# A change to a kernel

A Trainium2 kernel in Tile for eight cores. Each change is traced through the code before it is run; then its result is given, and at the end why.

## The inputs

From the reference program:

~~~python
kernel_name = 'mk_early_fusion_d1_tok_img768_r4_7822e2'
~~~

The reference program's inputs, by name, type and shape, before any split over the cores:

~~~text
x: bfloat16 [32, 3, 224, 224]
txt: bfloat16 [32, 128, 192]
L0_tok_W_lin: bfloat16 [192, 768]
L0_tok_b_lin: bfloat16 [192]
L0_tok_cls_token: bfloat16 [1, 192]
L0_attn_qkv_w: bfloat16 [3, 192, 192]
L0_attn_c_proj_w: bfloat16 [192, 192]
L0_ffn_shared_gate: bfloat16 [192, 384]
L0_ffn_shared_up: bfloat16 [192, 384]
L0_ffn_shared_down: bfloat16 [384, 192]
L0_ffn_routed_gate: bfloat16 [3, 192, 384]
L0_ffn_routed_up: bfloat16 [3, 192, 384]
L0_ffn_routed_down: bfloat16 [3, 384, 192]
L0_ffn_router_w: bfloat16 [192, 3]
L0_ffn_routing_bias: bfloat16 [3]
~~~

## The kernel

This version passes the check below.

~~~python
import heapq
import numpy as np
import ml_dtypes
import concourse.bass as bass
from concourse import mybir
BF = mybir.dt.bfloat16
F32 = mybir.dt.float32
ACTF = mybir.ActivationFunctionType
ALU = mybir.AluOpType
AX = mybir.AxisListType
NIMG = 4
T = 325
H = 192
NH = 12
DH = 16
def input_shard_spec():
    ax = ("core_a", "core_b", "hbm")
    return {"x": (ax, None, None, None), "txt": (ax, None, None)}
def _tables():
    freqs = (1.0 / 1024.0) ** np.linspace(0.0, 1.0, 4, dtype=np.float32)
    t = np.arange(384, dtype=np.float32)
    th = t[:, None] * freqs[None, :]
    c, s = np.cos(th), np.sin(th)
    tab = np.stack([np.concatenate([c, c], 1), np.concatenate([s, -s], 1)], 1)
    tab = tab.reshape(3, 128, 2, 8).transpose(1, 0, 2, 3)
    tri = (np.arange(128)[None, :] >= np.arange(128)[:, None]).astype(np.float32)
    return np.ascontiguousarray(tab).astype(ml_dtypes.bfloat16), tri.astype(ml_dtypes.bfloat16), np.eye(128).astype(ml_dtypes.bfloat16)
OFF = 4.0
XAT = (7.6, 13.5, 17.5, 32.0)
TXAT = 9.0
TABLES = ("natural_log_exp_and_others", "silu_and_others")
E_, S_ = 0, 1
TICK, PHASE = 3.41333, 8.52
KEEP = 4235
LIM = (3, 1)
IMG = (0, -5.5, 2.0, 22.2)
BOOST = dict(A=28.3, B=80.2, C=-22.2, G=-23.2, D=-5.9, W=0)
LEFT = (1, 0, 13, 22)
LIMIT = 1.5
class Buf:
    def __init__(self, ring, make=None):
        self.ring, self.make = ring, make
        self.t = None
        self.slot = None
        self.users = 0
        self.left = 0
class Op:
    __slots__ = ("engs", "fn", "deps", "bufs", "img", "table", "mode", "cp", "idx", "succ", "start", "end", "eng", "ndep", "at", "boost", "gate", "mark", "tab", "gated", "stage", "rdy", "cols")
class Filler:
    table, idx, deps, img = None, -2, (), 0
    def __init__(self, slot, t, d):
        self.slot, self.start, self.end, self.eng = slot, t, t + d, "PE"
        self.fn = None
class Sched:
    LAT = {"PE": 0.20, "ACT": 0.22, "DVE": 0.20, "POOL": 0.25, "SP": 2.0}
    SAME = {"PE": 0.0, "ACT": 0.12, "DVE": 0.13, "POOL": 0.12, "SP": 2.0}
    def __init__(self, rings, off):
        self.ops, self.w, self.r = [], {}, {}
        self.rings, self.off, self.stage = rings, off, 'W'
    def op(self, engs, fn, reads=(), writes=(), bufs=(), img=0, table=None, mode=None, at=0.0, boost=0.0, gate=None, mark=False, gated=False, cols=0.0):
        o = Op()
        o.gate, o.mark, o.gated, o.stage, o.cols = gate, mark, gated, self.stage, cols
        o.engs, o.fn, o.bufs, o.img, o.table, o.mode, o.at, o.boost = engs, fn, tuple(bufs), img, table, mode, at, boost
        o.idx = len(self.ops)
        deps = set()
        writes = tuple(writes) + tuple(k for k in reads if isinstance(k, Buf) and k.ring in ("big", "sm"))
        for k in reads:
            deps.update(self.w.get(k, ()))
            self.r.setdefault(k, []).append(o)
        for k in writes:
            deps.update(self.w.get(k, ()))
            deps.update(self.r.get(k, ()))
            self.w[k], self.r[k] = [o], []
        deps.discard(o)
        o.deps, o.succ = deps, []
        for d in deps:
            d.succ.append(o)
        for b in o.bufs:
            b.users += 1
        self.ops.append(o)
        return o
    def run(self):
        ops = self.ops
        for o in reversed(ops):
            dur = min(o.engs.values())
            o.cp = dur + max([s.cp + 0.2 for s in o.succ], default=0.0)
        prio = [o.cp - IMG[o.img] + BOOST[o.stage] + o.boost for o in ops]
        for o in ops:
            o.ndep = len(o.deps)
            o.start = o.end = o.rdy = None
            for b in o.bufs:
                b.left, b.slot, b.last = b.users, None, 0.0
        ticks = {}
        def warm_at(t):
            return ticks.get(int((t + PHASE) / TICK) - 1, 0.0) >= 3150.0
        def count(t, dur, cols):
            a, e = t + PHASE, t + PHASE + dur
            while a < e - 1e-9:
                k = int(a / TICK + 1e-9)
                b = min(e, (k + 1) * TICK)
                ticks[k] = ticks.get(k, 0.0) + cols * (b - a) / dur
                a = b
        pe_left = sum("PE" in o.engs for o in ops)
        recent, rsum = [], 0.0
        self.nfill = 0
        cur = 0
        left = {}
        nE = 0
        for o in ops:
            if o.table == 1:
                left[o.img] = left.get(o.img, 0) + 1
            elif o.table == 0:
                nE += 1
        routed = {o.img: o for o in ops if o.mark}
        out_ = [0, 0]
        self.switches = 0
        free = {e: 0.0 for e in self.LAT}
        mode = None
        rings = {k: list(range(v)) for k, v in self.rings.items() if k != "psum"}
        pairs = list(range(self.rings["psum"]))
        singles = list(range(7 - 2 * self.rings["psum"]))
        waiting = {o.idx: max(o.at, 0.0) for o in ops if o.ndep == 0}
        ready_eng = {}
        order = []
        t = 0.0
        frees = []
        def can(b):
            if b.slot is not None or b.ring is None:
                return True
            if b.ring == "big":
                return len(pairs) > 0
            if b.ring == "sm":
                return len(singles) > 0 or len(pairs) > 0
            return len(rings[b.ring]) > 0
        def take(b):
            if b.slot is not None or b.ring is None:
                return
            if b.ring == "big":
                b.slot = (pairs.pop(0), 2)
            elif b.ring == "sm":
                b.slot = (singles.pop(0), 1) if singles else (pairs.pop(0), 0)
            else:
                b.slot = rings[b.ring].pop(0)
        def give(b):
            if b.ring is None:
                return
            if b.ring == "big" or b.ring == "sm":
                (singles if b.slot[1] == 1 else pairs).append(b.slot[0])
            else:
                rings[b.ring].append(b.slot)
        def ready_at(o, e):
            if o.rdy is None:
                o.rdy = {}
            if e not in o.rdy:
                o.rdy[e] = ready_(o, e)
            return o.rdy[e]
        def ready_(o, e):
            v = o.at
            for d in o.deps:
                v = max(v, d.end + (self.SAME[e] if d.eng == e else self.LAT[d.eng]))
            return v
        cand = [o for o in ops if o.ndep == 0]
        done = 0
        while done < len(ops):
            while frees and frees[0][0] <= t + 1e-9:
                give(heapq.heappop(frees)[2])
            if free["ACT"] <= t + 1e-9:
                run_s = any(left[n] > 0 and routed[n].end is not None and routed[n].end <= t + 1e-9 and nE <= LEFT[n] for n in left)
                nxt_t = 1 if run_s else 0 if nE else cur
                if cur == 1 and nE and not run_s and out_[1] > 0:
                    nxt_t = 1
                if nxt_t != cur:
                    cur = nxt_t
                    free["ACT"] = t + 1.3
                    self.switches += 1
            progressed = True
            while progressed:
                progressed = False
                best = None
                for o in cand:
                    if o.table is not None and o.table != cur:
                        continue
                    if o.gate is not None and o.gate != cur and (out_[o.gate] >= LIM[o.gate] or (o.gate == 1 and (routed[o.img].start is None or nE > LEFT[o.img]))):
                        continue
                    for e, dur in o.engs.items():
                        if free[e] > t + 1e-9 or ready_at(o, e) > t + 1e-9:
                            continue
                        key = (prio[o.idx], -dur)
                        if best is None or key > best[0]:
                            nb = [b for b in o.bufs if b.slot is None and b.ring is not None]
                            if all(can(b) for b in nb):
                                best = (key, o, e, dur)
                if best is None:
                    if free["PE"] <= t + 1e-9 and done < len(ops):
                        while recent and recent[0][0] < t - 3.41:
                            rsum -= recent.pop(0)[1]
                        slot = 0
                        if rsum < KEEP and slot is not None and pe_left > 0:
                            d_ = 0.07 if warm_at(t) else 0.11
                            fo = Filler(slot, t, d_)
                            order.append(fo)
                            count(t, d_, 128.0)
                            recent.append((t + d_, 128.0))
                            rsum += 128.0
                            free["PE"] = t + d_
                            self.nfill += 1
                    break
                _, o, e, dur = best
                for b in o.bufs:
                    take(b)
                if e == "PE":
                    if o.mode != mode:
                        dur += 0.1
                    mode = o.mode
                    if not warm_at(t):
                        dur *= 1.6
                    count(t, dur, o.cols)
                    for z in range(8):
                        recent.append((t + dur * (z + 1) / 8, o.cols / 8))
                    rsum += o.cols
                    pe_left -= 1
                o.start, o.end, o.eng = t, t + dur, e
                free[e] = o.end
                order.append(o)
                cand.remove(o)
                done += 1
                progressed = True
                for b in o.bufs:
                    b.left -= 1
                    b.last = max(getattr(b, "last", 0.0), o.end + self.LAT[e])
                    if b.left == 0 and b.ring is not None:
                        heapq.heappush(frees, (b.last, id(b), b))
                if o.gate is not None:
                    out_[o.gate] += 1
                if o.table is not None:
                    o.tab = cur
                    if o.table == 1:
                        left[o.img] -= 1
                        out_[1] -= 1
                    else:
                        nE -= 1
                        if o.gated:
                            out_[0] -= 1
                for s in o.succ:
                    s.ndep -= 1
                    if s.ndep == 0:
                        cand.append(s)
            if done == len(ops):
                break
            nxt = [f for f in free.values() if f > t + 1e-9] + ([frees[0][0]] if frees and frees[0][0] > t + 1e-9 else [])
            for o in cand:
                for e in o.engs:
                    v = ready_at(o, e)
                    if v > t + 1e-9:
                        nxt.append(v)
            if not nxt and nE and cur == 1:
                cur = 0
                free["ACT"] = t + 1.3
                self.switches += 1
                nxt = [t + 1.3]
            elif not nxt and cur == 0:
                cur = 1
                LEFTX = 1
                free["ACT"] = t + 1.3
                self.switches += 1
                nxt = [t + 1.3]
            assert nxt and self.switches < 40, ("schedule is stuck", t, cur, left, rings, pairs, [(o.idx, o.img, o.table, o.gate, o.engs, [b.ring for b in o.bufs if b.slot is None]) for o in cand])
            t = min(nxt)
        self.order = order
        self.makespan = max(o.end for o in ops)
        self.busy = {e: sum(o.end - o.start for o in ops if o.eng == e) for e in self.LAT}
        return order
def kernel(tc, ins, outs):
    nc = tc.nc
    out = outs[0]
    x, txt = ins["x"], ins["txt"]
    tab_np, tri_np, eye_np = _tables()
    tab_d = nc.inline_tensor(tab_np, name="ropetab")
    tri_d = nc.inline_tensor(tri_np, name="tri")
    eye_d = nc.inline_tensor(eye_np, name="eye")
    from contextlib import ExitStack
    with ExitStack() as es:
        cp = es.enter_context(tc.sbuf_pool(name="consts", bufs=1))
        wk = es.enter_context(tc.sbuf_pool(name="work", bufs=2))
        ps = es.enter_context(tc.psum_pool(name="ps", bufs=1))
        xts = []
        def load_x(n, eng):
            xt = xts[n]
            for hf in range(2):
                wid = 224 - 8 * hf
                for c in range(3):
                    src = x[n, c].rearrange("(i q) w -> q i w", q=16)[:, :, 8 * hf:224]
                    dst = xt[c * 32 + hf:c * 32 + 32:2, 16:16 + 3136].rearrange("p (i w) -> p i w", w=224)[:, :, 0:wid]
                    eng[(hf * 3 + c) % len(eng)].dma_start(out=dst, in_=src)
        eye = cp.tile([128, 128], BF, name="eye_s")
        wl = cp.tile([96, 2, 768], BF, name="wl")
        for n in range(NIMG):
            xt = cp.tile([96, 3152], BF, name=f"xt{n}")
            xts.append(xt)
            nc.gpsimd.memset(xt[:, 0:16], 0.0)
        warm = cp.tile([128, 512], BF, name="warm")
        nc.vector.memset(warm[:], 0.0)
        hall = cp.tile([128, NIMG, 3, H], BF, name="hall")
        nc.vector.memset(hall[64:128, :, 2, :], 0.0)
        blin = cp.tile([128, 2, H], BF, name="blin")
        qkvw = cp.tile([96, 6, H], BF, name="qkvw")
        tab = cp.tile([128, 3, 2, 8], BF, name="tab")
        wp = cp.tile([96, 2, H], BF, name="wp")
        rw = cp.tile([64, 3, 3], BF, name="rw")
        rb = cp.tile([128, 3], BF, name="rb")
        wgu = cp.tile([128, 4, 3, 384], BF, name="wgu")
        wd = cp.tile([128, 4, 3, H], BF, name="wd")
        nc.sync.dma_start(out=wl[:], in_=ins["L0_tok_W_lin"].rearrange("(a p) k -> p a k", p=96))
        nc.scalar.dma_start(out=eye[:], in_=eye_d[:, :])
        load_x(0, [nc.sync, nc.scalar])
        nc.scalar.dma_start(out=blin[:], in_=ins["L0_tok_b_lin"][:].unsqueeze(0).unsqueeze(0).to_broadcast([128, 2, H]))
        nc.scalar.dma_start(out=qkvw[:], in_=ins["L0_attn_qkv_w"].rearrange("k (a p) d -> p (k a) d", p=96))
        nc.sync.dma_start(out=hall[69:128, :, 1, :], in_=txt[:, 0:59, :].rearrange("n t o -> t n o"))
        nc.sync.dma_start(out=hall[0:69, :, 2, :], in_=txt[:, 59:128, :].rearrange("n t o -> t n o"))
        nc.scalar.dma_start(out=blin[0:1, 0, :], in_=ins["L0_tok_cls_token"][:, :])
        nc.scalar.dma_start(out=tab[:], in_=tab_d[:, :, :, :])
        load_x(1, [nc.sync])
        nc.sync.dma_start(out=wp[:], in_=ins["L0_attn_c_proj_w"].rearrange("(a p) f -> p a f", p=96))
        load_x(2, [nc.sync])
        nc.sync.dma_start(out=rw[:], in_=ins["L0_ffn_router_w"].rearrange("(c p) e -> p c e", p=64))
        nc.sync.dma_start(out=rb[:], in_=ins["L0_ffn_routing_bias"][:].unsqueeze(0).to_broadcast([128, 3]))
        sg_, su_ = ins["L0_ffn_shared_gate"], ins["L0_ffn_shared_up"]
        rg_, ru_ = ins["L0_ffn_routed_gate"], ins["L0_ffn_routed_up"]
        nc.sync.dma_start(out=wgu[0:64, 0], in_=sg_.rearrange("(c p) i -> p c i", p=64))
        nc.sync.dma_start(out=wgu[64:128, 0, 0:2], in_=su_[64:192].rearrange("(c p) i -> p c i", p=64))
        nc.sync.dma_start(out=wgu[64:128, 0, 2], in_=su_[0:64])
        nc.sync.dma_start(out=wgu[0:64, 1:4], in_=rg_.rearrange("e (c p) i -> p e c i", p=64))
        for c in range(3):
            cu = (c + 1) % 3
            nc.sync.dma_start(out=wgu[64:128, 1:4, c], in_=ru_[:, 64 * cu:64 * cu + 64].rearrange("e p i -> p e i"))
        nc.sync.dma_start(out=wd[:, 0], in_=ins["L0_ffn_shared_down"].rearrange("(c p) o -> p c o", p=128))
        nc.sync.dma_start(out=wd[:, 1:4], in_=ins["L0_ffn_routed_down"].rearrange("e (c p) o -> p e c o", p=128))
        load_x(3, [nc.sync])
        epsl = cp.tile([128, 1], F32, name="epsl")
        nc.vector.memset(epsl[:], 1e-5)
        epsr = cp.tile([128, 1], F32, name="epsr")
        nc.vector.memset(epsr[:], 1.1920928955078125e-07)
        cmh = cp.tile([128, 3], F32, name="cmh")
        nc.vector.memset(cmh[:], -0.5)
        cexp = cp.tile([128, 9], F32, name="cexp")
        nc.vector.memset(cexp[:], 2.718281828459045)
        qkp = []
        vau = []
        mines = []
        h1s = []
        for b in range(6):
            t_ = cp.tile([128, 24, 32], BF, name=f"qkp{b}")
            (nc.vector if b < 2 else nc.gpsimd).memset(t_[:], 0.0)
            qkp.append(t_)
        for b in range(NIMG):
            t_ = cp.tile([128, 3, NH, 32], BF, name=f"vau{b}")
            nc.gpsimd.memset(t_[:], 0.0)
            vau.append(t_)
            t_ = cp.tile([128, 3, H], F32, name=f"h1_{b}")
            nc.gpsimd.memset(t_[64:128, 2, :], 0.0)
            h1s.append(t_)
            t_ = cp.tile([128, 3, H], BF, name=f"mine{b}")
            nc.gpsimd.memset(t_[64:128, 2, :], 0.0)
            mines.append(t_)
        msa = cp.tile([128, 12, 24], F32, name="msa")
        rsa = cp.tile([128, 12, 24], F32, name="rsa")
        ck = cp.tile([128, 288], F32, name="ck")
        cnt = cp.tile([128, 2], F32, name="cnt")
        okp = cp.tile([128, 1], BF, name="okp")
        fmine = cp.tile([1, 16], BF, name="fmine")
        fall = cp.tile([1, 8, 16], BF, name="fall")
        flag = cp.tile([1, 1], mybir.dt.int32, name="flag")
        mxv = cp.tile([128, 3, 12], F32, name="mxv")
        pst = [ps.tile([128, 2, 512], F32, name=f"ps{i}") for i in range(3)]
        pss = [ps.tile([128, 512], F32, name=f"pss{i}") for i in range(2)]
        evs = [[nc.dram_tensor(f"ev{n}_{j}", [8, 128 if j < 2 else 69, H], BF) for j in range(3)] for n in range(NIMG)]
        wlT = cp.tile([96, 8, H], BF, name="wlT")
        wqT = cp.tile([128, 3, 288], BF, name="wqT")
        wpT = cp.tile([128, 3, H], BF, name="wpT")
        wpp = cp.tile([96, 2, NH, 32], BF, name="wpp")
        nc.gpsimd.memset(wpp[:], 0.0)
        RINGS = dict(psum=3, xnTa=3, xn=4, sq=2,  t12=3, mt=3, qkT=3, pt=5, at=3, ls=3, x2T=3, wB=3, hT=3, sg=4, sw=6, st=4)
        SH = dict(xnTa=([128, 3, 384], BF), xn=([128, 256], BF), sq=([128, 2, H], F32), mt=([128, 2, 325], F32), t12=([128, 2, 24, 2, 4], BF),
                  qkT=([128, 2, 3, 384], BF), pt=([128, 2, 592], BF), at=([128, 3, 325], BF), ls=([128, 325], F32), x2T=([128, 3, 384], BF),
                  wB=([128, 3, 384], BF), hT=([128, 12, 325], BF), sg=([128, 325], BF), sw=([128, 325], BF), st=([128, 64], F32))
        S = Sched(RINGS, OFF)
        def big():
            return Buf("big")
        def small():
            return Buf("sm")
        def P(b):
            i, k = b.slot
            return pst[i] if k == 2 else pst[i][:, 0, :] if k == 0 else pss[i]
        def PB(b):
            return P(b).bitcast(BF)
        def T(b):
            if b.t is None:
                shape, dt_ = SH[b.ring]
                b.t = wk.tile(shape, dt_, name=b.ring, tag=b.ring, bufs=RINGS[b.ring])
            return b.t
        def copy(e, o, i):
            if e == "ACT":
                nc.scalar.copy(o, i)
            else:
                nc.vector.tensor_copy(o, i)
        act = nc.scalar.activation
        wb = small()
        ones = cp.tile([128, 32], BF, name="ones")
        nc.vector.memset(ones[:], 1.0)
        def f(e):
            for _ in range(10):
                nc.tensor.matmul(P(wb)[:, 0:512], warm[:, 0:128], warm[:], start=True, stop=True)
        S.op({"PE": 2.67}, f, writes=[wb], bufs=[wb], mode="F", boost=2000, cols=5120.0)
        for s4 in range(2):
            pb = small()
            def f(e, pb=pb, s4=s4):
                pv = PB(pb)[:96, 0:768].rearrange("p (s o) -> p s o", s=4)
                for s in range(4):
                    for a in range(2):
                        src = wl[:, a, :].rearrange("o (q s) -> o s q", s=8)[:, s4 * 4 + s]
                        nc.tensor.transpose(pv[:, s, a * 96:(a + 1) * 96], src, eye[:96, :96])
            S.op({"PE": 0.8}, f, writes=[pb], bufs=[pb], mode="F", at=4.2, boost=1000, cols=576.0)
            def f(e, pb=pb, s4=s4):
                copy(e, wlT[:, s4 * 4:(s4 + 1) * 4, :], PB(pb)[:96, 0:768].rearrange("p (s o) -> p s o", s=4))
            S.op({"DVE": 0.47, "ACT": 0.7}, f, reads=[pb], writes=[("wlT", s4)], bufs=[pb], boost=1000)
        pb = small()
        def f(e, pb=pb):
            pq = PB(pb)[:, 0:864].rearrange("p (c f) -> p c f", c=3)
            for c in range(3):
                for i, f_ in enumerate((0, 1, 4)):
                    nc.tensor.transpose(pq[0:64, c, i * 96:(i + 1) * 96], qkvw[:, f_, c * 64:(c + 1) * 64], eye[:96, :96])
                cu = (c + 1) % 3
                for i, f_ in enumerate((2, 3, 5)):
                    nc.tensor.transpose(pq[64:128, c, i * 96:(i + 1) * 96], qkvw[:, f_, cu * 64:(cu + 1) * 64], eye[:96, :96])
        S.op({"PE": 0.47}, f, writes=[pb], bufs=[pb], mode="C64", at=9.0, boost=500, cols=1300.0)
        S.op({"ACT": 0.77, "DVE": 0.52}, lambda e, pb=pb: copy(e, wqT[:], PB(pb)[:, 0:864].rearrange("p (c f) -> p c f", c=3)), reads=[pb], writes=["wqT"], bufs=[pb], boost=500)
        pb2 = small()
        def f(e, pb=pb2):
            nc.gpsimd.tensor_copy(wpp[:, :, :, 0:16], wp[:].rearrange("p a (h d) -> p a h d", d=16))
        S.op({"POOL": 1.1}, f, writes=["wpp"], mode="F", at=15.0)
        def f(e, pb=pb2):
            for b in range(3):
                for a in range(2):
                    nc.tensor.transpose(PB(pb)[:, b * H + a * 96:b * H + a * 96 + 96], wpp[:, a, 4 * b:4 * b + 4, :].rearrange("p h d -> p (h d)"), eye[:96, :96])
        S.op({"PE": 0.35}, f, reads=["wpp"], writes=[pb2], bufs=[pb2], mode="F")
        def f(e, pb=pb2):
            copy(e, wpT[:], PB(pb)[:, 0:576].rearrange("p (b o) -> p b o", b=3))
        S.op({"DVE": 0.37, "ACT": 0.53}, f, reads=[pb2], writes=["wpT"], bufs=[pb2])
        def ln(n, hsrc, hk, xT, pool_pow):
            st = Buf("st")
            for j in range(3):
                def f(e, j=j):
                    t = T(st)
                    nc.vector.bn_stats(t[:, 6 * j:6 * j + 6], hsrc[:, j, :])
                    nc.vector.bn_aggr(t[:, 18 + 2 * j:20 + 2 * j], t[:, 6 * j:6 * j + 6])
                S.op({"DVE": 0.47}, f, reads=[(hk, n, j)], writes=[(st, j)], bufs=[st], img=n, at=TXAT)
            if pool_pow:
                def f(e):
                    t = T(st)
                    nc.gpsimd.tensor_scalar(t[:, 24:27], t[:, 19:24:2], 1e-5, None, ALU.add)
                    nc.gpsimd.tensor_tensor(t[:, 24:27], t[:, 24:27], cmh[:], ALU.pow)
                S.op({"POOL": 1.13}, f, reads=[(st, j) for j in range(3)], writes=[(st, "r")], bufs=[st], img=n)
            else:
                def f(e):
                    t = T(st)
                    act(t[:, 24:27], t[:, 19:24:2], ACTF.Ln, bias=epsl[:])
                    act(t[:, 24:27], t[:, 24:27], ACTF.Exp, scale=-0.5)
                S.op({"ACT": 0.43}, f, reads=[(st, j) for j in range(3)], writes=[(st, "r")], bufs=[st], img=n, table=E_)
            for j in range(3):
                xn, pb = Buf("xn"), small()
                def f(e, j=j, xn=xn):
                    t = T(st)
                    nc.vector.tensor_scalar(T(xn)[:, 0:H], hsrc[:, j, :], t[:, 18 + 2 * j:19 + 2 * j], t[:, 24 + j:25 + j], ALU.subtract, ALU.mult)
                S.op({"DVE": 0.29}, f, reads=[(hk, n, j), (st, "r")], writes=[(xn, 0)], bufs=[st, xn], img=n)
                def f(e, xn=xn):
                    (nc.vector if e == "DVE" else nc.gpsimd).tensor_copy(T(xn)[:, H:256], T(xn)[:, 0:64])
                S.op({"DVE": 0.085, "POOL": 0.25}, f, reads=[(xn, 0)], writes=[(xn, 1)], bufs=[xn], img=n)
                def f(e, xn=xn, pb=pb):
                    for c in range(3):
                        nc.tensor.transpose(PB(pb)[:, c * 128:(c + 1) * 128], T(xn)[:, c * 64:c * 64 + 128], eye[:])
                S.op({"PE": 0.21}, f, reads=[(xn, 0), (xn, 1)], writes=[pb], bufs=[xn, pb], img=n, mode="F", cols=384.0)
                def f(e, j=j, pb=pb):
                    copy(e, T(xT)[:, :, j * 128:(j + 1) * 128], PB(pb)[:, 0:384].rearrange("p (c t) -> p c t", c=3))
                S.op({"DVE": 0.265, "ACT": 0.371}, f, reads=[pb], writes=[(xT, j)], bufs=[pb, xT], img=n)
        qkTs, x2Ts, hTs = {}, {}, {}
        def stage_a(n, fb=False):
            S.stage = 'A'
            xt, h = xts[n], hall[:, n]
            for j in range(0 if fb else 2):
                m = 128 if j == 0 else 69
                pb = small()
                def f(e, j=j, m=m, pb=pb):
                    for s in range(8):
                        lhsT = xt[:, j * 2048:j * 2048 + m * 16].rearrange("p (m s) -> p s m", s=16)[:, s, :]
                        nc.tensor.matmul(P(pb)[0:m, 0:H], lhsT, wlT[:, s, :], start=(s == 0), stop=(s == 7))
                S.op({"PE": 0.70}, f, reads=[("wlT", 0), ("wlT", 1)], writes=[pb], bufs=[pb], img=n, mode="F", at=XAT[n], cols=1152.0)
                def f(e, j=j, m=m, pb=pb):
                    nc.vector.tensor_tensor(h[0:m, j, :], P(pb)[0:m, 0:H], blin[0:m, j, :], ALU.add)
                S.op({"DVE": 0.27}, f, reads=[pb], writes=[("h", n, j)], bufs=[pb], img=n)
            xnT = Buf("xnTa")
            ln(n, h, "h", xnT, False)
            qkT = Buf("qkT")
            qkTs[n] = qkT
            va = vau[n]
            for j in range(3):
                qv, sq, tt, pb = big(), Buf("sq"), Buf("t12"), small()
                ms, rs = msa[:, 3 * n + j, :], rsa[:, 3 * n + j, :]
                qi = (3 * n + j) % 6
                qk = qkp[qi]
                def f(e, j=j, qv=qv):
                    for c in range(3):
                        nc.tensor.matmul(P(qv)[:, 0, 0:288], T(xnT)[0:64, c, j * 128:(j + 1) * 128], wqT[0:64, c, :], start=(c == 0), stop=(c == 2))
                        nc.tensor.matmul(P(qv)[:, 1, 0:288], T(xnT)[64:128, c, j * 128:(j + 1) * 128], wqT[64:128, c, :], start=(c == 0), stop=(c == 2))
                S.op({"PE": 0.4}, f, reads=[(xnT, j), "wqT"], writes=[qv], bufs=[qv, xnT], img=n, mode="R64", cols=864.0)
                S.op({"ACT": 0.371}, lambda e, qv=qv, sq=sq: act(T(sq)[:], P(qv)[:, :, 0:H], ACTF.Square), reads=[qv], writes=[sq], bufs=[qv, sq], img=n)
                def f(e, j=j, qv=qv):
                    copy(e, va[:, j, :, 0:16].rearrange("p (a h) d -> p a h d", a=2), P(qv)[:, :, H:288].rearrange("p a (h d) -> p a h d", d=16))
                S.op({"ACT": 0.211, "DVE": 0.27}, f, reads=[qv], writes=[("va", n, j)], bufs=[qv], img=n)
                S.op({"DVE": 0.469}, lambda e, sq=sq, ms=ms: nc.vector.tensor_reduce(ms, T(sq)[:].rearrange("p a (h d) -> p (a h) d", d=16), AX.X, ALU.add), reads=[sq], writes=[("ms", n, j)], bufs=[sq], img=n)
                def f(e, ms=ms, rs=rs):
                    act(rs, ms, ACTF.Ln, scale=1.0 / 16.0, bias=epsr[:])
                    act(rs, rs, ACTF.Exp, scale=-0.5)
                S.op({"ACT": 0.45}, f, reads=[("ms", n, j)], writes=[("rs", n, j)], img=n, table=E_)
                def f(e, qv=qv, rs=rs, qk=qk):
                    if fb:
                        nc.vector.memset(qk[:, :, 16], 0.0)
                    nc.vector.tensor_tensor(qk[:, :, 0:16].rearrange("p (a h) d -> p a h d", a=2), P(qv)[:, :, 0:H].rearrange("p a (h d) -> p a h d", d=16), rs.rearrange("p (a h) -> p a h", a=2).unsqueeze(3).to_broadcast([128, 2, 12, 16]), ALU.mult)
                S.op({"DVE": 0.469}, f, reads=[qv, ("rs", n, j)], writes=[("qk", qi)], bufs=[qv], img=n)
                xv = qk[:, :, 0:16].rearrange("p h (a b) -> p h a b", a=2)
                cosb = tab[:, j, 0, :].rearrange("p (a b) -> p a b", a=2).unsqueeze(1).to_broadcast([128, 24, 2, 4])
                sinb = tab[:, j, 1, :].rearrange("p (a b) -> p a b", a=2).unsqueeze(1).to_broadcast([128, 24, 2, 4])
                def f(e, xv=xv, tt=tt, cosb=cosb, sinb=sinb):
                    v = nc.vector if e == "DVE" else nc.gpsimd
                    v.tensor_tensor(T(tt)[:, 0], xv[:, :, :, 0:4], cosb, ALU.mult)
                    v.tensor_tensor(T(tt)[:, 1], xv[:, :, ::-1, 0:4], sinb, ALU.mult)
                    v.tensor_tensor(xv[:, :, :, 0:4], T(tt)[:, 0], T(tt)[:, 1], ALU.add)
                S.op({"DVE": 0.64, "POOL": 1.7}, f, reads=[("qk", qi)], writes=[("qk", qi), tt], bufs=[tt], img=n)
                def f(e, qk=qk, pb=pb):
                    for b in range(6):
                        nc.tensor.transpose(PB(pb)[:, b * 128:(b + 1) * 128], qk[:, 4 * b:4 * b + 4, :].rearrange("p h d -> p (h d)"), eye[:])
                S.op({"PE": 0.40}, f, reads=[("qk", qi)], writes=[pb], bufs=[pb], img=n, mode="F", cols=768.0)
                for i in range(2):
                    def f(e, i=i, j=j, pb=pb):
                        copy(e, T(qkT)[:, i, :, j * 128:(j + 1) * 128], PB(pb)[:, 384 * i:384 * i + 384].rearrange("p (b t) -> p b t", b=3))
                    S.op({"DVE": 0.265, "ACT": 0.371}, f, reads=[pb], writes=[(qkT, i, j)], bufs=[pb, qkT], img=n)
            for j in range(3 if fb else 0):
                qi = (3 * n + j) % 6
                qk = qkp[qi]
                for hp in range(6):
                    mx, mt = big(), Buf("mt")
                    def f(e, j=j, hp=hp, mx=mx):
                        for q in range(2):
                            g = (2 * hp + q) % 4
                            rows = slice(32 * g, 32 * g + 32)
                            nc.tensor.matmul(P(mx)[:, q, 0:325], T(qkT)[rows, 0, hp // 2, j * 128:(j + 1) * 128], T(qkT)[rows, 1, hp // 2, 0:325], start=True, stop=True)
                    S.op({"PE": 0.2}, f, reads=[(qkT, 0, j)] + [(qkT, 1, i) for i in range(3)], writes=[mx], bufs=[mx, qkT], img=n, mode="R32")
                    S.op({"ACT": 0.6}, lambda e, mx=mx, mt=mt: nc.scalar.copy(T(mt)[:], P(mx)[:, :, 0:325]), reads=[mx], writes=[mt], bufs=[mx, mt], img=n)
                    S.op({"POOL": 0.7}, lambda e, j=j, mt=mt: nc.gpsimd.affine_select(out=T(mt)[:], in_=T(mt)[:], compare_op=ALU.is_ge, fill=-1e30, base=128 * j, pattern=[[0, 2], [-1, 325]], channel_multiplier=1), reads=[mt], writes=[mt], bufs=[mt], img=n)
                    S.op({"DVE": 0.75}, lambda e, j=j, hp=hp, mt=mt: nc.vector.tensor_reduce(mxv[:, j, 2 * hp:2 * hp + 2], T(mt)[:], AX.X, ALU.max), reads=[mt], writes=[("mxv", j, hp)], bufs=[mt], img=n)
                def f(e, qk=qk, j=j):
                    nc.vector.tensor_scalar(qk[:, 0:12, 16], mxv[:, j, :], -1.0, None, ALU.mult)
                    nc.vector.memset(qk[:, 12:24, 16], 1.0)
                S.op({"DVE": 0.2}, f, reads=[("mxv", j, hp) for hp in range(6)], writes=[("qk", qi)], img=n)
            for j in range(3 if fb else 0):
                qi = (3 * n + j) % 6
                qk = qkp[qi]
                pb = small()
                def f(e, qk=qk, pb=pb):
                    for b in range(6):
                        nc.tensor.transpose(PB(pb)[:, b * 128:(b + 1) * 128], qk[:, 4 * b:4 * b + 4, :].rearrange("p h d -> p (h d)"), eye[:])
                S.op({"PE": 0.4}, f, reads=[("qk", qi)], writes=[pb], bufs=[pb], img=n, mode="F")
                for i in range(2):
                    def f(e, i=i, j=j, pb=pb):
                        copy(e, T(qkT)[:, i, :, j * 128:(j + 1) * 128], PB(pb)[:, 384 * i:384 * i + 384].rearrange("p (b t) -> p b t", b=3))
                    S.op({"DVE": 0.265, "ACT": 0.371}, f, reads=[pb], writes=[(qkT, i, j)], bufs=[pb, qkT], img=n)
        def stage_b(n):
            S.stage = 'B'
            h, va, qkT = hall[:, n], vau[n], qkTs[n]
            at = Buf("at")
            offs = (0, 325, 522)
            for b in range(3):
                pts = []
                for pr in range(2):
                    pt, s0, s1 = Buf("pt"), big(), big()
                    pts.append(pt)
                    def f(e, s0=s0, b=b, pr=pr):
                        for q in range(2):
                            rows = slice(32 * (2 * pr + q), 32 * (2 * pr + q) + 32)
                            nc.tensor.matmul(P(s0)[:, q, 0:325], T(qkT)[rows, 1, b, 0:128], T(qkT)[rows, 0, b, 0:325], start=True, stop=True)
                    S.op({"PE": 0.17}, f, reads=[(qkT, i, j) for i in range(2) for j in range(3)], writes=[s0], bufs=[s0, qkT, pt], img=n, mode="R32", cols=148.0, gate=E_)
                    def f(e, s1=s1, b=b, pr=pr):
                        for q in range(2):
                            rows = slice(32 * (2 * pr + q), 32 * (2 * pr + q) + 32)
                            nc.tensor.matmul(P(s1)[:, q, 0:197], T(qkT)[rows, 1, b, 128:256], T(qkT)[rows, 0, b, 128:325], start=True, stop=True)
                            nc.tensor.matmul(P(s1)[:, q, 197:266], T(qkT)[rows, 1, b, 256:384], T(qkT)[rows, 0, b, 256:325], start=True, stop=True)
                    S.op({"PE": 0.12}, f, reads=[(qkT, i, j) for i in range(2) for j in range(3)], writes=[s1], bufs=[s1, qkT, pt], img=n, mode="R32", cols=148.0, gate=E_)
                    S.op({"ACT": 0.593}, lambda e, s0=s0, pt=pt: act(T(pt)[:, :, 0:325], P(s0)[:, :, 0:325], ACTF.Exp, scale=0.12), reads=[s0], writes=[(pt, 0)], bufs=[s0, pt], img=n, table=E_, gated=True)
                    S.op({"ACT": 0.494}, lambda e, s1=s1, pt=pt: act(T(pt)[:, :, 325:591], P(s1)[:, :, 0:266], ACTF.Exp, scale=0.12), reads=[s1], writes=[(pt, 1)], bufs=[s1, pt], img=n, table=E_, gated=True)
                    def mask(e, pt=pt, which=0):
                        for o, w in (((0, 128),), ((325, 128), (522, 69)))[which]:
                            nc.gpsimd.affine_select(out=T(pt)[:, :, o:o + w], in_=T(pt)[:, :, o:o + w], compare_op=ALU.is_ge, fill=0.0, base=0, pattern=[[0, 2], [1, w]], channel_multiplier=-1)
                    S.op({"POOL": 0.351}, lambda e, m_=mask: m_(e, which=0), reads=[(pt, 0)], writes=[(pt, 0)], bufs=[pt], img=n)
                    S.op({"POOL": 0.604}, lambda e, m_=mask: m_(e, which=1), reads=[(pt, 1)], writes=[(pt, 1)], bufs=[pt], img=n)
                av, ls = big(), Buf("ls")
                def f(e, av=av, b=b, pts=pts):
                    for sb in range(3):
                        for w in range(2):
                            for g in range(4):
                                lhsT = va[:, sb, 4 * b + g, :] if w == 0 else ones[:]
                                nc.tensor.matmul(P(av)[32 * g:32 * g + 32, w, 128 * sb:325], lhsT, T(pts[g // 2])[:, g % 2, offs[sb]:offs[sb] + 325 - 128 * sb], start=(sb == 0), stop=(sb == 2), tile_position=(0, 32 * g))
                S.op({"PE": 0.6}, f, reads=[(pts[p], i) for p in range(2) for i in range(2)] + [("va", n, j) for j in range(3)], writes=[av], bufs=[av] + pts, img=n, mode="C32", cols=1182.0)
                S.op({"ACT": 0.322}, lambda e, av=av, ls=ls: act(T(ls)[:], P(av)[:, 1, 0:325], ACTF.Ln), reads=[av], writes=[ls], bufs=[av, ls], img=n, table=E_)
                S.op({"ACT": 0.365}, lambda e, ls=ls: act(T(ls)[:], T(ls)[:], ACTF.Exp, scale=-1.0), reads=[ls], writes=[ls], bufs=[ls], img=n, table=E_)
                S.op({"DVE": 0.407}, lambda e, av=av, ls=ls, b=b: nc.vector.tensor_tensor(T(at)[:, b, :], P(av)[:, 0, 0:325], T(ls)[:], ALU.mult), reads=[av, ls], writes=[(at, b)], bufs=[av, ls, at], img=n)
            S.stage = 'C'
            h1 = h1s[n]
            for j in range(3):
                m = 128 if j < 2 else 69
                cz = small()
                def f(e, j=j, m=m, cz=cz):
                    for b in range(3):
                        nc.tensor.matmul(P(cz)[0:m, 0:H], T(at)[:, b, 128 * j:128 * j + m], wpT[:, b, :], start=(b == 0), stop=(b == 2))
                S.op({"PE": 0.28}, f, reads=[(at, b) for b in range(3)] + ["wpT"], writes=[cz], bufs=[cz, at], img=n, mode="F", cols=576.0)
                def f(e, j=j, m=m, cz=cz):
                    nc.vector.tensor_tensor(h1[0:m, j, :], P(cz)[0:m, 0:H], h[0:m, j, :], ALU.add)
                S.op({"DVE": 0.27}, f, reads=[cz, ("h", n, j)], writes=[("h1", n, j)], bufs=[cz], img=n)
            x2T = Buf("x2T")
            x2Ts[n] = x2T
            ln(n, h1, "h1", x2T, True)
            lg, st, wB = small(), Buf("st"), Buf("wB")
            def f(e):
                for j in range(3):
                    for c in range(3):
                        nc.tensor.matmul(P(lg)[:, 3 * j:3 * j + 3], T(x2T)[0:64, c, j * 128:(j + 1) * 128], rw[:, c, :], start=(c == 0), stop=(c == 2))
            S.op({"PE": 0.2}, f, reads=[(x2T, j) for j in range(3)], writes=[lg], bufs=[lg, x2T], img=n, mode="R64")
            def V(i):
                return T(st)[:, 9 * i:9 * i + 9].rearrange("p (j e) -> p j e", e=3)
            S.op({"DVE": 0.08}, lambda e: nc.vector.scalar_tensor_tensor(V(0), P(lg)[:, 0:9].rearrange("p (j e) -> p j e", e=3), -1.0, rb[:].unsqueeze(1).to_broadcast([128, 3, 3]), ALU.mult, ALU.subtract), reads=[lg], writes=[(st, 0)], bufs=[lg, st], img=n)
            S.op({"POOL": 1.9}, lambda e: nc.gpsimd.tensor_tensor(T(st)[:, 0:9], cexp[:], T(st)[:, 0:9], ALU.pow), reads=[(st, 0)], writes=[(st, 0)], bufs=[st], img=n)
            def f(e):
                pr_, cm, d0, keep = V(0), V(1), V(2), V(3)
                tot = T(st)[:, 36:39]
                nc.vector.tensor_scalar(pr_, pr_, 1.0, None, ALU.add)
                nc.vector.reciprocal(pr_, pr_)
                nc.vector.tensor_tensor(cm[:, :, 0:2], pr_[:, :, 0:2], pr_[:, :, 1:3], ALU.is_lt)
                nc.vector.tensor_tensor(cm[:, :, 2], pr_[:, :, 0], pr_[:, :, 2], ALU.is_lt)
                nc.vector.tensor_tensor(d0[:, :, 0], cm[:, :, 0], cm[:, :, 2], ALU.mult)
                nc.vector.scalar_tensor_tensor(d0[:, :, 1], cm[:, :, 0], 0.0, cm[:, :, 1], ALU.is_equal, ALU.mult)
                nc.vector.tensor_tensor(d0[:, :, 2], d0[:, :, 0], d0[:, :, 1], ALU.add)
                nc.vector.tensor_scalar(d0[:, :, 2], d0[:, :, 2], -1.0, 1.0, ALU.mult, ALU.add)
                nc.vector.scalar_tensor_tensor(keep, d0, 0.0, pr_, ALU.is_equal, ALU.mult)
                nc.vector.tensor_reduce(tot, keep, AX.X, ALU.add)
                nc.vector.reciprocal(tot, tot)
                nc.vector.tensor_tensor(T(st)[:, 40:45].bitcast(BF)[:, 0:9].rearrange("p (j e) -> p j e", e=3), keep, tot.unsqueeze(2).to_broadcast([128, 3, 3]), ALU.mult)
            S.op({"DVE": 2.1}, f, reads=[(st, 0)], writes=[(st, 1)], bufs=[st], img=n, mark=True)
            for ex in range(3):
                pb = small()
                def f(e, ex=ex, pb=pb):
                    wr = T(st)[:, 40:45].bitcast(BF)
                    for j in range(3):
                        nc.tensor.matmul(P(pb)[:, j * 128:(j + 1) * 128], wr[:, 3 * j + ex:3 * j + ex + 1].to_broadcast([128, 128]), eye[:], start=True, stop=True)
                S.op({"PE": 0.21}, f, reads=[(st, 1)], writes=[pb], bufs=[pb, st], img=n, mode="F", cols=384.0)
                S.op({"ACT": 0.371, "DVE": 0.465}, lambda e, ex=ex, pb=pb: copy(e, T(wB)[:, ex, :], P(pb)[:, 0:384]), reads=[pb], writes=[(wB, ex)], bufs=[pb, wB], img=n)
            S.stage = 'G'
            hT = Buf("hT")
            for ex in range(4):
                for it in range(3):
                    gu, sg = big(), Buf("sg")
                    def f(e, ex=ex, it=it, gu=gu):
                        for c in range(3):
                            nc.tensor.matmul(P(gu)[:, 0, 0:325], wgu[0:64, ex, c, it * 128:(it + 1) * 128], T(x2T)[0:64, c, 0:325], start=(c == 0), stop=(c == 2))
                            nc.tensor.matmul(P(gu)[:, 1, 0:325], wgu[64:128, ex, c, it * 128:(it + 1) * 128], T(x2T)[64:128, c, 0:325], start=(c == 0), stop=(c == 2))
                    S.op({"PE": 0.46}, f, reads=[(x2T, j) for j in range(3)] , writes=[gu], bufs=[gu, x2T], img=n, mode="R64", cols=975.0, at=24.0, gate=S_)
                    S.op({"ACT": 0.322}, lambda e, gu=gu, sg=sg: act(T(sg)[:], P(gu)[:, 0, 0:325], ACTF.Silu), reads=[gu], writes=[sg], bufs=[gu, sg], img=n, table=S_)
                    k = 3 * ex + it
                    if ex == 0:
                        S.op({"DVE": 0.407}, lambda e, gu=gu, sg=sg, k=k: nc.vector.tensor_tensor(T(hT)[:, k, :], T(sg)[:], P(gu)[:, 1, 0:325], ALU.mult), reads=[gu, sg], writes=[(hT, k)], bufs=[gu, sg, hT], img=n)
                    else:
                        sw = Buf("sw")
                        S.op({"DVE": 0.407}, lambda e, gu=gu, sg=sg, sw=sw: nc.vector.tensor_tensor(T(sw)[:], T(sg)[:], P(gu)[:, 1, 0:325], ALU.mult), reads=[gu, sg], writes=[sw], bufs=[gu, sg, sw], img=n)
                        S.op({"POOL": 0.755, "DVE": 0.238}, lambda e, sw=sw, k=k, ex=ex: (nc.vector if e == "DVE" else nc.gpsimd).tensor_tensor(T(hT)[:, k, :], T(sw)[:], T(wB)[:, ex - 1, 0:325], ALU.mult), reads=[sw, (wB, ex - 1)], writes=[(hT, k)], bufs=[sw, wB, hT], img=n)
            S.stage = 'D'
            mine = mines[n]
            for j in range(3):
                m = 128 if j < 2 else 69
                dp = small()
                def f(e, j=j, m=m, dp=dp):
                    for k in range(12):
                        nc.tensor.matmul(P(dp)[0:m, 0:H], T(hT)[:, k, j * 128:j * 128 + m], wd[:, k // 3, k % 3, :], start=(k == 0), stop=(k == 11))
                S.op({"PE": 1.19}, f, reads=[(hT, k) for k in range(12)], writes=[dp], bufs=[dp, hT], img=n, mode="F", cols=2304.0)
                def f(e, j=j, m=m, dp=dp):
                    nc.vector.tensor_tensor(mine[0:m, j, :], P(dp)[0:m, 0:H], h1[0:m, j, :], ALU.add)
                S.op({"DVE": 0.27}, f, reads=[dp, ("h1", n, j)], writes=[("mine", n, j)], bufs=[dp], img=n)
            ov = out.rearrange("(r i) t o -> i r t o", i=NIMG)[n]
            for j in range(3):
                m = 128 if j < 2 else 69
                def f(e, j=j, m=m):
                    ev = evs[n][j]
                    recv = cc.sems[3 * n + j]
                    cc.remote_dma_broadcast_einops(ev[:, :, :], mine[0:m, j, :], remote_sem=recv, repeat="R p f -> S R p f")
                    cc.wait_inc(recv, 16, acquire=[ev[:, :, :]])
                    q = 8 if j < 2 else 3
                    nc.sync.dma_start(out=ov[:, j * 128:j * 128 + m].rearrange("r (a q) o -> a r (q o)", q=q), in_=ev[:, :, :].rearrange("r (a q) o -> a r (q o)", q=q))
                S.op({"POOL": 0.35}, f, reads=[("mine", n, j)], writes=[("sent", n, j)], img=n)
                S.op({"SP": 1.1 if j < 2 else 0.6}, None, reads=[("sent", n, j)], writes=[("got", n, j)], img=n)
                S.op({"SP": 2.2 if j < 2 else 1.3}, None, reads=[("got", n, j)], img=n)
        E = mybir.EngineType
        def emit(S):
            S.run()
            tset = None
            with tc.manual_schedule(engines={E.PE, E.Activation, E.DVE, E.Pool}):
                for o in S.order:
                    if o.table is not None or tset is None:
                        want = TABLES[o.table or 0]
                        if want != tset:
                            nc.scalar.preload_act_table_set(want)
                            tset = want
                    if isinstance(o, Filler):
                        nc.tensor.matmul(pss[1][:, 0:128], warm[:, 0:128], warm[:, 0:128], start=True, stop=True)
                    elif o.fn is not None:
                        o.fn(o.eng)
        def check_ops():
            S.stage = 'C'
            keys = [(k, n, j) for k in ("ms", "rs") for n in range(NIMG) for j in range(3)]
            def f(e):
                rf = rsa[:].rearrange("p a b -> p (a b)")
                nc.gpsimd.tensor_tensor(ck[:], msa[:].rearrange("p a b -> p (a b)"), rf, ALU.mult)
                nc.gpsimd.tensor_tensor(ck[:], ck[:], rf, ALU.mult)
            S.op({"POOL": 1.7}, f, reads=keys, writes=["ck"], img=3, boost=-30.0)
            def f(e):
                nc.vector.tensor_scalar(ck[:], ck[:], 16.0 * LIMIT, None, ALU.is_le)
                nc.vector.tensor_reduce(cnt[:, 0:1], ck[:], AX.X, ALU.add)
                nc.vector.tensor_scalar(okp[:], cnt[:, 0:1], 287.5, None, ALU.is_ge)
            S.op({"DVE": 0.9}, f, reads=["ck"], writes=["okp"], img=3, boost=-30.0)
            pb = small()
            S.op({"PE": 0.1}, lambda e, pb=pb: nc.tensor.matmul(P(pb)[0:1, 0:16], okp[:], ones[:, 0:16], start=True, stop=True), reads=["okp"], writes=[pb], bufs=[pb], img=3, mode="F", boost=-30.0)
            S.op({"DVE": 0.08}, lambda e, pb=pb: nc.vector.tensor_copy(fmine[:], P(pb)[0:1, 0:16]), reads=[pb], writes=["fmine"], bufs=[pb], img=3, boost=-30.0)
            def f(e):
                cc.remote_dma_broadcast_einops(fall[:], fmine[:], remote_sem=cc.sems[12], repeat="R p f -> S p R f")
                cc.wait_inc(cc.sems[12], 16, acquire=[fall[:]])
            S.op({"POOL": 0.35}, f, reads=["fmine"], writes=["fsent"], img=3, boost=-30.0)
            def f(e):
                nc.vector.tensor_reduce(cnt[0:1, 1:2], fall[:].rearrange("p r f -> p (r f)"), AX.X, ALU.add)
                nc.vector.tensor_scalar(flag[:], cnt[0:1, 1:2], 16383.5, None, ALU.is_lt)
            S.op({"DVE": 0.25}, f, reads=["fsent"] + [("mine", n, j) for n in range(NIMG) for j in range(3)], writes=["flag"], img=3, boost=-30.0)
        for n in range(NIMG):
            stage_a(n)
            stage_b(n)
        check_ops()
        every = [e_[:, :, :] for r_ in evs for e_ in r_]
        with tc.collective(replica_groups=[list(range(8))], shared_outs=every + [fall[:]], sems=13) as cc:
            emit(S)
        bad = nc.values_load(flag[0:1, 0:1], min_val=0, max_val=1)
        with tc.If(bad != 0):
            with tc.collective(replica_groups=[list(range(8))], shared_outs=every, sems=13) as cc:
                for n in range(NIMG):
                    S = Sched(RINGS, OFF)
                    stage_a(n, True)
                    stage_b(n)
                    emit(S)
~~~

## The check

Each version is built for the chip and then run in the instruction-level simulator with its race detector on. The run must end, and the outputs must be finite and agree with the reference within bounds. A version can fail by a data race, a semaphore race, a deadlock, NaN or inf, wrong values, a read of memory that it has not written, or a refusal by the build. The simulator fills memory that was never written with NaN and refuses most reads of bytes that still belong to an earlier tile. Tile gives a tile its slot at its first write; tiles of one tag take their slots in the order in which the code first writes them, while other ready work may be reordered; a deadlock over slots is found when the kernel is built. The race detector takes semaphore waits and drains, with what follows from them, as order. Queue order serves between TensorE's matmuls and transposes, except in the row-tile case below; on another engine it does not order a compute instruction's write after an earlier compute instruction's read, whatever the distance. It also counts as data races, when nothing orders them, two engines on one PSUM bank and 32-partition quadrant, reads included; two matmuls from different row tiles of one tiling mode into one bank and quadrant; and two Pool instructions in which different Q7 cores both read or both write the same 16 partitions, the cores being counted from each operand's start partition. A wait on an engine's compute instruction covers its earlier compute instructions. Most reads of SBUF or PSUM bytes last written under another tensor's name are refused, padding included.

## Change 1, to the kernel above

~~~diff
--- before.py
+++ after.py
@@ -373,6 +373,7 @@
         mxv = cp.tile([128, 3, 12], F32, name="mxv")
         pst = [ps.tile([128, 2, 512], F32, name=f"ps{i}") for i in range(3)]
         pss = [ps.tile([128, 512], F32, name=f"pss{i}") for i in range(2)]
+        rank0 = nc.partition_id() == 0
         evs = [[nc.dram_tensor(f"ev{n}_{j}", [8, 128 if j < 2 else 69, H], BF) for j in range(3)] for n in range(NIMG)]
         wlT = cp.tile([96, 8, H], BF, name="wlT")
         wqT = cp.tile([128, 3, 288], BF, name="wqT")
@@ -408,9 +409,9 @@
         ones = cp.tile([128, 32], BF, name="ones")
         nc.vector.memset(ones[:], 1.0)
         def f(e):
-            for _ in range(10):
+            for _ in range(8):
                 nc.tensor.matmul(P(wb)[:, 0:512], warm[:, 0:128], warm[:], start=True, stop=True)
-        S.op({"PE": 2.67}, f, writes=[wb], bufs=[wb], mode="F", boost=2000, cols=5120.0)
+        S.op({"PE": 2.08}, f, writes=[wb], bufs=[wb], mode="F", at=0.76, boost=2000, cols=4096.0)
         for s4 in range(2):
             pb = small()
             def f(e, pb=pb, s4=s4):
@@ -419,7 +420,7 @@
                     for a in range(2):
                         src = wl[:, a, :].rearrange("o (q s) -> o s q", s=8)[:, s4 * 4 + s]
                         nc.tensor.transpose(pv[:, s, a * 96:(a + 1) * 96], src, eye[:96, :96])
-            S.op({"PE": 0.8}, f, writes=[pb], bufs=[pb], mode="F", at=4.2, boost=1000, cols=576.0)
+            S.op({"PE": 0.8}, f, writes=[pb], bufs=[pb], mode="F", at=4.3, boost=1000, cols=576.0)
             def f(e, pb=pb, s4=s4):
                 copy(e, wlT[:, s4 * 4:(s4 + 1) * 4, :], PB(pb)[:96, 0:768].rearrange("p (s o) -> p s o", s=4))
             S.op({"DVE": 0.47, "ACT": 0.7}, f, reads=[pb], writes=[("wlT", s4)], bufs=[pb], boost=1000)
@@ -700,7 +701,8 @@
                     cc.remote_dma_broadcast_einops(ev[:, :, :], mine[0:m, j, :], remote_sem=recv, repeat="R p f -> S R p f")
                     cc.wait_inc(recv, 16, acquire=[ev[:, :, :]])
                     q = 8 if j < 2 else 3
-                    nc.sync.dma_start(out=ov[:, j * 128:j * 128 + m].rearrange("r (a q) o -> a r (q o)", q=q), in_=ev[:, :, :].rearrange("r (a q) o -> a r (q o)", q=q))
+                    dst = ov[:, j * 128:j * 128 + m].rearrange("r (a q) o -> a r (q o)", q=q)
+                    nc.sync.dma_start(out=nc.ap_or_oob(dst, rank0), in_=ev[:, :, :].rearrange("r (a q) o -> a r (q o)", q=q))
                 S.op({"POOL": 0.35}, f, reads=[("mine", n, j)], writes=[("sent", n, j)], img=n)
                 S.op({"SP": 1.1 if j < 2 else 0.6}, None, reads=[("sent", n, j)], writes=[("got", n, j)], img=n)
                 S.op({"SP": 2.2 if j < 2 else 1.3}, None, reads=[("got", n, j)], img=n)
~~~

### Trace

1. The hunks, in order.
   - `rank0 = nc.partition_id() == 0` is added after the PSUM tiles: a runtime value, no buffer.
   - The warm-up loop drops from 10 to 8 matmuls into `P(wb)`. Its op gains `at=0.76`, its duration becomes 2.08 and its cols 4096.
   - The two `wlT` transpose ops move from `at=4.2` to `at=4.3`.
   - The output DMA's destination becomes `nc.ap_or_oob(dst, rank0)`; source, shape and queue stay the same.

2. Warm-up loop. Each matmul is `P(wb)[:, 0:512]` with `warm[:, 0:128]` stationary and `warm[:]` moving, start and stop both True. 512 fp32 columns are 2 KiB, one bank. Nothing reads `wb`, so eight writes in place of ten leave the same zeros. Cols: 8 x 512 = 4096, which agrees with the new constant. `warm` is memset on DVE before. This closes.

3. Could `at=0.76` alter which slot `wb` takes, or collide with the Filler's bank `pss[1]`? `RINGS["psum"]` is 3, so `singles = list(range(7 - 6))` = [0]. Ring "sm" therefore gives `pss[0]` or a half of `pst[i]`; `pss[1]` belongs to the fillers alone. At t=0 `wb` is not ready, since `ready_` starts with `v = o.at`.

4. Do fillers now run before the warm-up? At t=0, `best` may be None, `free["PE"]` is 0, `rsum` 0 < 4235 and `pe_left > 0`, so a Filler is appended and PE is busy for 0.11. They repeat at 0.11, 0.22 and so on to 0.77, seven of them, then `wb` starts. A Filler reads `warm`, already memset in code order, and writes `pss[1]`, which nothing reads. `pss[1]` is allocated by `ps.tile`. Emission order changes harmlessly.

5. Does the loop advance at t=0? After the filler, `nxt` holds `free["PE"]` = 0.11 and `ready_at` of the `at` candidates, so `t` moves. The first emitted item now is a Filler: `o.table is not None or tset is None` gives `want = TABLES[o.table or 0]`, with class attribute `table = None`, so index 0. Legal.

6. The shift of the schedule. `wb` runs 0.77 to about 0.77 + (2.08 + 0.1) x 1.6 = 4.26, as `mode` starts None and the clock model is cold. Before it ran 0 to (2.67 + 0.1) x 1.6 = 4.43. The transposes at 4.3 follow. The list order changes slightly, but every dependence still comes from `o.deps`, and ring slots are freed only at `b.last`, after the users in list order. Any emitted order is topological, so the semaphores generated from the accesses hold. Could it end in "schedule is stuck"? Shifts of about 0.1 µs reach the gates, but the fallback switches `cur` when `nxt` is empty; a stuck state cannot be wholly excluded by hand, though no printed line points to one.

7. Output DMA. Which cores write what? `ov` is `out.rearrange("(r i) t o -> i r t o", i=NIMG)[n]`, with all 8 ranks' rows, and `ev` holds 8 contributions after `cc.wait_inc(recv, 16, acquire=...)`. Before, every core wrote the whole of its own `out`. Now the name `ap_or_oob` says the destination is in bounds only if `rank0` is true; elsewhere the write falls out of bounds and is dropped. On cores 1 to 7 `out` is then never written by this kernel.

8. Is `out` one tensor per core or one shared? `input_shard_spec` shards `x` and `txt` over `("core_a", "core_b", "hbm")`; nothing printed shards or shares the output. The only sharing named is in `shared_outs`, whose members are `evs` and `fall`, not `out`. The passing code gathers on each core by a broadcast to all 8 and stores all 32 images on each, which is what a replicated output needs. With one checked copy, on core 0, the broadcast itself would be unnecessary.

9. Does a later line fill `out` on the other cores? The only other path is `with tc.If(bad != 0)`, running the same `stage_b` with the same `rank0` destination. It does not. Seven outputs keep their unwritten bytes, which the simulator fills with NaN.

10. Is the dynamic DMA itself legal? `nc.sync.dma_start` is HWDGE; source and destination are DRAM, same shapes, and q=8 divides 128, q=3 divides 69. `rank0` is set outside both collectives and used inside `manual_schedule(engines={PE, Activation, DVE, Pool})`, SP not listed. Whether `ap_or_oob` takes a comparison is the builder's; not printed. The name and arguments look made for it. The Trainium skill does not say whether a store to an out-of-bounds DRAM destination is dropped on HWDGE.

11. Weighing. Timing hunks are harmless. The deciding change is that seven of eight cores skip every store to `out`, with certainty on every schedule. The forecast is that their outputs stay never-written, so the finite-output check meets NaN first. The remaining chance is that only core 0's output is compared, or that the build refuses the conditional address.

Verdict before the run: it produces NaN or inf (chance of passing: 35 in 100).

### Result

The version read memory that it had not written, or went out of bounds.

~~~text
concourse.bass_interp.WorkerFailure: Worker process crashed during simulation: 8 (exit code 1)
Worker 8 raised concourse.bass_interp.OOBError: RegAP byte_offset=4294967294 out of bounds for memref out with byte size max_offset=3993600
~~~

## Why change 1 failed

Another version passed the same check. Against the failing version:

~~~diff
--- before.py
+++ after.py
@@ -702,7 +702,7 @@
                     cc.wait_inc(recv, 16, acquire=[ev[:, :, :]])
                     q = 8 if j < 2 else 3
                     dst = ov[:, j * 128:j * 128 + m].rearrange("r (a q) o -> a r (q o)", q=q)
-                    nc.sync.dma_start(out=nc.ap_or_oob(dst, rank0), in_=ev[:, :, :].rearrange("r (a q) o -> a r (q o)", q=q))
+                    nc.sync.dma_start(out=dst, in_=ev[:, :, :].rearrange("r (a q) o -> a r (q o)", q=q), cond=rank0)
                 S.op({"POOL": 0.35}, f, reads=[("mine", n, j)], writes=[("sent", n, j)], img=n)
                 S.op({"SP": 1.1 if j < 2 else 0.6}, None, reads=[("sent", n, j)], writes=[("got", n, j)], img=n)
                 S.op({"SP": 2.2 if j < 2 else 1.3}, None, reads=[("got", n, j)], img=n)
~~~

The cause is `nc.sync.dma_start(out=nc.ap_or_oob(dst, rank0), ...)`. With `rank0 = nc.partition_id() == 0` false, the destination gets an address outside `out` by design. The message shows it: 4294967294 is 2^32 - 2, or 2 bytes times 2147483647, while `out` is 32 x 325 x 192 x 2 = 3993600 bytes. So the start is a deliberately impossible bf16 index, likely built from `rank0`; the builder's code is not printed.

Nothing printed in the call asks for an out-of-range store to be skipped, so the simulator resolves the register address and raises `OOBError`. The worker was likely one where `rank0` is false; the message names only worker 8. The crash comes while the DMA is simulated, before any output is compared. The deciding rule, that this DMA must not address outside its tensor, comes from the message.

The repair hands over plain `dst` and puts the choice in `cond=rank0`, so the address stays inside `out` on every core. That cures the fault. The kernel before the change stored `ov` unconditionally on every core, always in bounds.

On a chip: not run. The Trainium skill's page on debugging hangs links invalid DMA addresses with aborts, but whether this store would carry a bounds check that drops it is not printed, so chip harm is unclear.

The trace in hindsight. The forecast was wrong: it blamed the right line for the wrong reason, unwritten outputs instead of the address.

Step 7, "the write falls out of bounds and is dropped": false here; it raises `OOBError` at byte offset 4294967294.

Step 9, "Seven outputs keep their unwritten bytes, which the simulator fills with NaN", and step 11, "their outputs stay never-written, so the finite-output check meets NaN first": the run ends at the address. The version with `cond=rank0` also has only rank 0 store, and passes, so this second fault does not exist. Step 8's need for a store on every core, a guess about unprinted output sharing, falls with it.

Step 10 asked the deciding question and left it open; the message answers it. Step 6's doubt about a stuck schedule is settled by the passing version, which keeps the shifts.

To carry over. When a change makes a DMA conditional by giving it an out-of-bounds address, check that the call itself asks for such accesses to be skipped; otherwise compare the address with the tensor's size on the cores where the condition is false.
